# A change to a kernel

A Trainium2 kernel in Tile. Each change is traced through the code before it is run; then its result is given, and at the end why.

## The inputs

From the reference program:

~~~python
kernel_name = 'mk_gnn_ffn_d4_gnn_r32_64c004'
~~~

The reference program's inputs, by name, type and shape:

~~~text
x: float32 [3125, 256]
src: int32 [50000]
dst: int32 [50000]
edge_attr_4: float32 [50000, 4]
edge_attr_8: float32 [50000, 8]
L0_gnn_W: float32 [256, 256]
L0_gnn_a: float32 [512]
L0_ffn_router_w: float32 [32, 256]
L0_ffn_router_b: float32 [32]
L0_ffn_W1: float32 [32, 256, 64]
L0_ffn_b1: float32 [32, 64]
L0_ffn_W2: float32 [32, 64, 256]
L0_ffn_b2: float32 [32, 256]
L1_gnn_w1_s: float32 [64, 64]
L1_gnn_w1_v: float32 [64, 64]
L1_gnn_wsc_s: float32 [64, 64]
L1_gnn_wsc_v: float32 [64, 64]
L1_gnn_w2_s: float32 [128, 64]
L1_gnn_w2_v: float32 [128, 64]
L1_gnn_fc_w1: float32 [8, 64]
L1_gnn_fc_w2: float32 [64, 64]
L1_gnn_fc_w3: float32 [64, 256]
L1_gnn_g_s: float32 [64]
L1_gnn_g_v: float32 [64]
L1_ffn_router_w1: float32 [256, 128]
L1_ffn_router_b1: float32 [128]
L1_ffn_router_w2: float32 [128, 6]
L1_ffn_router_b2: float32 [6]
L1_ffn_expert_w1: float32 [6, 256, 256]
L1_ffn_expert_b1: float32 [6, 256]
L1_ffn_expert_w2: float32 [6, 256, 256]
L1_ffn_expert_b2: float32 [6, 256]
L1_ffn_expert_w3: float32 [6, 256, 256]
L1_ffn_expert_b3: float32 [6, 256]
L2_gnn_Wq: float32 [256, 256]
L2_gnn_bq: float32 [256]
L2_gnn_Wk: float32 [256, 256]
L2_gnn_bk: float32 [256]
L2_gnn_Wv: float32 [256, 256]
L2_gnn_bv: float32 [256]
L2_gnn_Wo: float32 [256, 256]
L2_gnn_bo: float32 [256]
L2_gnn_W1: float32 [256, 512]
L2_gnn_b1: float32 [512]
L2_gnn_W2: float32 [512, 256]
L2_gnn_b2: float32 [256]
L2_gnn_g1: float32 [256]
L2_gnn_be1: float32 [256]
L2_gnn_g2: float32 [256]
L2_gnn_be2: float32 [256]
L2_ffn_Wr: float32 [256, 8]
L2_ffn_br: float32 [8]
L2_ffn_W1: float32 [8, 256, 256]
L2_ffn_b1: float32 [8, 256]
L2_ffn_g1: float32 [8, 256]
L2_ffn_be1: float32 [8, 256]
L2_ffn_m1: float32 [8, 256]
L2_ffn_v1: float32 [8, 256]
L2_ffn_W2: float32 [8, 256, 256]
L2_ffn_b2: float32 [8, 256]
L2_ffn_g2: float32 [8, 256]
L2_ffn_be2: float32 [8, 256]
L2_ffn_m2: float32 [8, 256]
L2_ffn_v2: float32 [8, 256]
L2_ffn_Wo: float32 [8, 256, 256]
L2_ffn_bo: float32 [8, 256]
L3_gnn_W: float32 [4, 256, 64]
L3_gnn_att: float32 [4, 128]
L3_ffn_router_w: float32 [8, 256]
L3_ffn_w1: float32 [8, 256, 256]
L3_ffn_b1: float32 [8, 256]
L3_ffn_w2: float32 [8, 256, 256]
L3_ffn_b2: float32 [8, 256]
~~~

## The kernel

This version passes the check below. Parts that the changes do not touch are left out, as marked.

~~~python
import math
from contextlib import ExitStack
import numpy as np
import concourse.bass as bass
import concourse.tile as tile
from concourse import mybir
from concourse.masks import make_identity
F32 = mybir.dt.float32
BF16 = mybir.dt.bfloat16
I32 = mybir.dt.int32
U32 = mybir.dt.uint32
AF = mybir.ActivationFunctionType
OP = mybir.AluOpType
# ... lines 14 to 16 left out
P = 128
N = 3125
NT = 25
NP = NT * P
D = 256
E = 50000
ET = 392
# ... lines 24 to 29 left out
NH = 4
HD = 64
# ... lines 32 to 34 left out
class Net:
# ... lines 36 to 38 left out
    def pool(self, ctx, name, bufs=1, space=None):
        kw = {} if space is None else {"space": space}
        return ctx.enter_context(self.tc.tile_pool(name=name, bufs=bufs, **kw))
    def load(self, dst, src):
        self.nc.sync.dma_start(out=dst, in_=src)
    def rows(self, ap, n):
        return bass.AP(tensor=ap.tensor, offset=ap.offset, ap=[[0, P], [1, n]])
    def evac(self, dst, src):
        self.flip ^= 1
        if self.flip:
            self.nc.vector.tensor_copy(dst, src)
        else:
            self.nc.scalar.copy(dst, src)
# ... lines 52 to 58 left out
        mv = pool.tile([P, NT, 2], F32, name=f"mv_{key}")
# ... lines 60 to 67 left out
    def normalize(self, dst, src, st, t):
        mv, rstd = st
# ... lines 70 to 72 left out
    def transpose_rows(self, psum, dst, src, t, tag="tp"):
# ... lines 74 to 91 left out
        for t0 in range(0, NT, 4):
# ... lines 93 to 153 left out
            py = psum.tile([P, D], F32, name="py", bufs=2)
# ... lines 155 to 159 left out
            ph = psum.tile([P, 512], F32, name="ph", bufs=3)
# ... lines 161 to 170 left out
            py = psum.tile([P, D], F32, name="py", bufs=2)
# ... lines 172 to 176 left out
    def start(self, ctx):
# ... lines 178 to 198 left out
        self.before = const.tile([P, P], F32, name="before")
        nc.vector.tensor_scalar(self.before, before_i, 0.0, None, op0=OP.is_lt)
        dram = self.pool(ctx, "dram", 1, DRAM)
        self.count = dram.tile([ATT_DRAM + P, 1], F32, name="count")
        self.bias = dram.tile([NP, NP], F32, name="bias")
        self.ytab = dram.tile([NP, D], F32, name="ytab")
# ... lines 205 to 277 left out
    def gnn0(self, ctx):
# ... lines 279 to 287 left out
        with ExitStack() as c:
            tp = self.pool(c, "g0t")
            work = self.pool(c, "g0tw", 2)
            xT, _ = self.ln_T(c, tp, "g0")
            psum = self.pool(c, "g0tp", 2, PSUM)
            for t in range(NT):
                ph = psum.tile([P, D], F32, name="ph")
# ... lines 295 to 308 left out
        psum = self.pool(ctx, "g0p", 1, PSUM)
# ... lines 310 to 341 left out
    def ffn0(self, ctx):
# ... lines 343 to 366 left out
        xT, _ = self.ln_T(ctx, pool, "f0")
# ... lines 368 to 391 left out
        work = self.pool(ctx, "f0w", 1)
        psum = self.pool(ctx, "f0p", 1, PSUM)
# ... lines 394 to 399 left out
                ph = psum.tile([P, 512], F32, name="ph", bufs=3)
# ... lines 401 to 510 left out
        work = self.pool(c, "msw", 2)
        psum = self.pool(c, "msp", 1, PSUM)
# ... lines 513 to 603 left out
    def ffn1(self, ctx):
# ... lines 605 to 622 left out
        xT, _ = self.ln_T(ctx, pool, "f1")
        with ExitStack() as c:
# ... lines 625 to 628 left out
                ph = psum.tile([P, 512], F32, name="ph")
# ... lines 630 to 639 left out
            ww = tp.tile([P, NT, 2], F32, name="ww")
# ... lines 641 to 648 left out
        work = self.pool(ctx, "f1w", 2)
        psum = self.pool(ctx, "f1p", 2, PSUM)
# ... lines 651 to 670 left out
        nc.scalar.activation(s, s, AF.Exp, bias=b0, accum_out=den)
# ... lines 672 to 684 left out
        nc.vector.tensor_scalar(dst, pa, den, None, op0=OP.mult)
# ... lines 686 to 698 left out
    def gnn2(self, ctx):
# ... lines 700 to 715 left out
        with ExitStack() as c:
# ... lines 717 to 720 left out
            with ExitStack() as c2:
# ... lines 722 to 741 left out
                for b0, wd in BLOCKS:
                    hT = work.tile([P, 2, 512], F32, name="hT", bufs=2)
                    for t in range(b0 // P, (b0 + wd) // P):
                        o = t * P - b0
                        hn = work.tile([P, D], F32, name="hn")
# ... lines 747 to 759 left out
                            ph = psum.tile([P, 512], F32, name="ph")
# ... lines 761 to 770 left out
            for i in range(NT):
                bt = self.load_bias(work, i)
                hn = work.tile([P, NH, HD], F32, name="hn")
# ... lines 774 to 814 left out
        work = self.pool(ctx, "g2fw", 2)
        psum = self.pool(ctx, "g2fp", 2, PSUM)
# ... lines 817 to 822 left out
        for b0, wd in BLOCKS:
            hT = work.tile([P, 2, 512], F32, name="hT")
            ts = range(b0 // P, (b0 + wd) // P)
            for t in ts:
                o = t * P - b0
                hn = work.tile([P, D], F32, name="hn", bufs=3)
# ... lines 829 to 839 left out
                ph = psum.tile([P, 512], F32, name="ph")
# ... lines 841 to 847 left out
                py = psum.tile([P, D], F32, name="py")
# ... lines 849 to 851 left out
    def ffn2(self, ctx):
# ... lines 853 to 860 left out
        for b, g, be, m, v in (("b1", "g1", "be1", "m1", "v1"), ("b2", "g2", "be2", "m2", "v2")):
            shift, scale, be, m, v = col(b), col(g), col(be), col(m), col(v)
# ... lines 863 to 875 left out
        xT, _ = self.ln_T(ctx, pool, "f2")
# ... lines 877 to 883 left out
        work = self.pool(ctx, "f2w", 2)
        psum = self.pool(ctx, "f2p", 2, PSUM)
# ... lines 886 to 900 left out
    def gnn3(self, ctx):
# ... lines 902 to 906 left out
        with ExitStack() as c:
# ... lines 908 to 912 left out
            at = tp.tile([P, 2, NH, HD], F32, name="at")
# ... lines 914 to 919 left out
            xT, _ = self.ln_T(c, tp, "g3")
# ... lines 921 to 939 left out
        work = self.pool(ctx, "g3w", 2)
        psum = self.pool(ctx, "g3p", 1, PSUM)
# ... lines 942 to 965 left out
    def ffn3(self, ctx):
# ... lines 967 to 977 left out
        with ExitStack() as c:
# ... lines 979 to 989 left out
            ww = tp.tile([P, NT, 2], F32, name="ww")
# ... lines 991 to 998 left out
        work = self.pool(ctx, "f3w", 2)
        psum = self.pool(ctx, "f3p", 2, PSUM)
# ... lines 1001 to 1027 left out
NB = 25
BN = 125
# ... lines 1030 to 1038 left out
XG = 5
ECH = 391
STAGES = ((98, 0, 3), (196, 3, 6), (270, 6, 9), (330, 9, 11), (370, 11, 13), (ECH, 13, CAP))
FILL = 14
PS = (slice(0, 112), slice(112, BN))
# ... lines 1044 to 1046 left out
SYNC = mybir.DependencyInfo(mybir.DependencyClass.Sync, mybir.DependencyReason.DATA)
class Fast:
# ... lines 1049 to 1052 left out
    def pool(self, ctx, name, bufs=1, space=None):
        kw = {} if space is None else {"space": space}
        return ctx.enter_context(self.tc.tile_pool(name=name, bufs=bufs, **kw))
    def load(self, dst, src):
        self.nc.sync.dma_start(out=dst, in_=src)
# ... lines 1058 to 1060 left out
    def rows(self, ap, n, off=0):
        return bass.AP(tensor=ap.tensor, offset=ap.offset + off, ap=[[0, P], [1, n]])
    def evac(self, dst, src):
        self.flip ^= 1
        if self.flip:
            self.nc.vector.tensor_copy(dst, src)
        else:
            self.nc.scalar.copy(dst, src)
# ... lines 1069 to 1203 left out
    def meta_rows(self, meta, pool):
# ... lines 1205 to 1207 left out
        for n in ("src", "dst"):
            i = pool.tile([P, ET], I32, name=f"{n}i")
            self.load(i, self.a[n])
            f.append(pool.tile([P, ET], F32, name=f"{n}f"))
# ... lines 1212 to 1221 left out
    def places(self, work, psum, k0, k1):
        nc = self.nc
        for c0 in range(k0, k1, 19):
# ... lines 1225 to 1229 left out
            pp = psum.tile([P, 19, 26], F32, name="ps", bufs=2)[:, :n, :]
# ... lines 1231 to 1234 left out
            ps = work.tile([P, 19], F32, name="pps", bufs=2)[:, :n]
            nc.vector.tensor_reduce(ps, pf, AX.X, OP.add)
            nc.vector.tensor_copy(self.pos[:, c0 : c0 + n], ps)
    def hrows(self, tp, work, psum, srow):
# ... lines 1239 to 1243 left out
        rs = self.rsqrt_v(tp, v, "h")
        mr = tp.tile([P, NB], F32, name="hmr")
# ... lines 1246 to 1253 left out
            pw = psum.tile([P, 258], F32, name="ph", bufs=2)
# ... lines 1255 to 1258 left out
            pa = psum.tile([P, 258], F32, name="ph", bufs=2)
# ... lines 1260 to 1275 left out
            ph = psum.tile([P, 258], F32, name="ph", bufs=2)
# ... lines 1277 to 1284 left out
        pt = psum.tile([P, 258], F32, name="ph", bufs=2)
# ... lines 1286 to 1335 left out
    def gnn0(self, ctx):
# ... lines 1337 to 1353 left out
        work = self.pool(ctx, "g0w", 2)
# ... lines 1355 to 1358 left out
        def bucket(i, b):
            _, s0, s1 = STAGES[i]
# ... lines 1361 to 1363 left out
            ld = nc.sync.dma_start(
                out=rd[:, :n, :], in_=self.list[r0 : r0 + n * P, :HEAD].rearrange("(p c) f -> p c f", c=n))
            tc.declare_no_dep(ld.ins, group=f"late{i}", reason="rows behind these slots")
            for st in before[i]:
                tc.add_manual_dep(ld.ins, st, SYNC, reason="the rows of these slots")
# ... lines 1369 to 1384 left out
            pa = bp.tile([P, 258], F32, name="ps", bufs=deep["pa"])
# ... lines 1386 to 1408 left out
        before, sent = {}, []
        def loads(g):
            e0 = g * 8 * P
            at = win.tile([16, 4 * P], F32, name="at", bufs=2)
# ... lines 1413 to 1430 left out
            nc.tensor.matmul(p1, self.w1, S.pop(("at", g)), start=True, stop=True)
# ... lines 1432 to 1447 left out
        def send(g, c0):
# ... lines 1449 to 1458 left out
                ph = wpsum.tile([P, 258], F32, name="ph", bufs=2)
# ... lines 1460 to 1465 left out
            for c in range(2):
                nc.scalar.activation(wv[:, c, 1::2, :], pv[:, c, 1::2, :], AF.Copy,
                                     scale=self.meta[:, k0 + 4 * c, 2:3])
# ... lines 1469 to 1491 left out
        todo, live, routes = [], [], []
        npad = self.pad.shape[1]
        self.places(win, wpsum, 0, 16)
        rows = self.hrows(pool, win, wpsum, srow)
        for i in range(NW + 3):
# ... lines 1497 to 1505 left out
            for c0 in range(4):
# ... lines 1507 to 1514 left out
                if len(todo) + len(live):
                    live = self.advance(todo, live, 1 if c0 < 3 or len(todo) > 25 else 0)
# ... lines 1517 to 1520 left out
        while live:
            live = self.advance(todo, live, 0)
# ... lines 1523 to 1526 left out
        while todo or live or routes:
            live = self.advance(todo, live, 1)
            if routes and next(routes[0], self) is self:
                routes.pop(0)
    def advance(self, todo, live, n):
        live = live + [todo.pop(0) for _ in range(min(n, len(todo)))]
        return [t for t in live if next(t, self) is not self]
# ... lines 1534 to 1541 left out
        for _ in range(3):
# ... lines 1543 to 1551 left out
        nc.vector.tensor_scalar(dst, dst, big, None, op0=OP.add)
        nc.vector.tensor_scalar(dst, dst, big, None, op0=OP.subtract)
# ... lines 1554 to 1563 left out
    def norm_rows(self, work, t0, key):
        nc = self.nc
        mv = work.tile([P, XG, 2], F32, name=f"{key}mv", bufs=2)
# ... lines 1567 to 1573 left out
    def put_rows(self, table, t0, rows):
        self.nc.sync.dma_start(out=table[t0 * P : (t0 + XG) * P].rearrange("(t p) f -> p t f", p=P), in_=rows)
# ... lines 1576 to 1594 left out
    def route0(self, work, psum, t0):
        nc, tc = self.nc, self.tc
        mv, rs = self.norm_rows(work, t0, "r0")
# ... lines 1598 to 1600 left out
        mr = work.tile([P, XG], F32, name="mr0", bufs=2)
        nc.vector.scalar_tensor_tensor(mr, mv[:, :, 0], -1.0, rs, op0=OP.mult, op1=OP.mult)
        pl = psum.tile([P, XG, 32], F32, name="pa", bufs=1)
        for k in range(XG):
            xk = xn[:, k, :]
            nc.scalar.activation(xk, self.x[t0 + k], AF.Identity, bias=mr[:, k : k + 1], scale=rs[:, k : k + 1])
# ... lines 1607 to 1610 left out
            nc.scalar.copy(xT, pt)
# ... lines 1612 to 1615 left out
        self.put_rows(self.xt0, t0, xn)
# ... lines 1617 to 1639 left out
        for k in range(XG):
# ... lines 1641 to 1643 left out
            tc.declare_no_dep(st.ins, group="ids0", reason="other rows")
            tc.add_to_no_dep_group("ids0", st.ins)
            self.last0.append(st.ins.name)
    def ffn0(self, ctx):
# ... lines 1648 to 1650 left out
        psum = self.pool(ctx, "f0p", 2, PSUM)
        work = self.pool(ctx, "f0w", 3)
        ytab = self.dram.tile([T0 * P, D], F32, name="y0")
# ... lines 1654 to 1659 left out
        nc.vector.tensor_tensor(tst, tend, nt, OP.subtract)
        nc.vector.tensor_scalar(tst, tst, float(P), None, op0=OP.mult)
        idt = pool.tile([T0, P], F32, name="idt")
        ld = nc.gpsimd.indirect_dma_start(
            out=idt, out_offset=None, in_=self.ids0.rearrange("(r p) o -> r (p o)", p=P),
            in_offset=bass.IndirectOffsetOnAxis(ap=lx, axis=0))
        for n in self.last0[-24:]:
            tc.add_manual_dep(ld.ins, n, SYNC, reason="the nodes' rows")
# ... lines 1668 to 1678 left out
        for k in range(3):
            h = pool.tile([65, P], F32, name=f"hT{k}")
            nc.vector.memset(h[64:65], 1.0)
            hT.append(h)
        for i in range(T0):
# ... lines 1684 to 1696 left out
            ph = psum.tile([64, P], F32, name="ph", bufs=2)
# ... lines 1698 to 1700 left out
            nc.scalar.activation(h[:64], ph, AF.Relu, bias=w[:64, 384:385])
            py = psum.tile([P, D], F32, name="py", bufs=2)
# ... lines 1703 to 1705 left out
            nc.scalar.dma_start(out=ytab[i * P : (i + 1) * P, :], in_=y)
        live = []
        for t in range(NB):
            g = work.tile([P, D], F32, name="g", bufs=6)
            nc.gpsimd.indirect_dma_start(
                out=g[:BN], out_offset=None, in_=ytab,
                in_offset=bass.IndirectOffsetOnAxis(ap=yi[:BN, t : t + 1], axis=0))
            nc.vector.tensor_tensor(self.x[t][:BN], self.x[t][:BN], g[:BN], OP.add)
            if t % XG == XG - 1 and STOP > 1:
                live.append(self.pre1(work, psum, t - XG + 1))
            live = self.advance([], live, 0)
        while live:
            live = self.advance([], live, 0)
    def start1(self, pool):
# ... lines 1720 to 1723 left out
        for i, (ws, wv) in enumerate((("L1_gnn_w1_s", "L1_gnn_w1_v"), ("L1_gnn_wsc_s", "L1_gnn_wsc_v"))):
# ... lines 1725 to 1739 left out
    def pre1(self, work, psum, t0):
        nc = self.nc
        mv, rs = self.norm_rows(work, t0, "p1")
        yield
        yt = work.tile([P, XG, D], F32, name="yt", bufs=2)
        for k in range(XG):
            x = self.x[t0 + k]
            xn = work.tile([P, D], F32, name="xn1", bufs=3)
            m, r = mv[:, k, 0:1], rs[:, k : k + 1]
            nc.vector.tensor_scalar(xn[:, :64], x[:, :64], m, r, op0=OP.subtract, op1=OP.mult)
            nc.vector.tensor_scalar(
                xn[:, 64:].rearrange("p (d u) -> p d u", d=3), x[:, 64:].rearrange("p (u d) -> p d u", d=3),
                m, r, op0=OP.subtract, op1=OP.mult)
# ... lines 1753 to 1757 left out
            po = psum.tile([P, 2, 2, P], F32, name="py", bufs=2)
            for j in range(2):
                nc.tensor.matmul(po[:, j], xT[:, j, :], self.blk[:, j], start=True, stop=True)
            nc.scalar.copy(yt[:, k, :].rearrange("p (j f) -> p j f", j=2), po[:, :, 0, :])
            nc.scalar.copy(self.sc[:, t0 + k, :].rearrange("p (j f) -> p j f", j=2), po[:, :, 1, :])
            yield
        self.put_rows(self.y1, t0, yt)
# ... lines 1765 to 1770 left out
    def gnn1(self, ctx):
        nc, a, tc = self.nc, self.a, self.tc
        PARTS = ((0, 6), (6, 12), (12, CAP))
        work = self.pool(ctx, "g1w", 2)
        psum = self.pool(ctx, "g1p", 2, PSUM)
        pool = self.pool(ctx, "g1q")
        msg = []
        for k in range(2):
            m = pool.tile([P, 6, 514], F32, name=f"msg{k}")
            nc.gpsimd.memset(m[:, :, 512:], 1.0)
            msg.append(m)
# ... lines 1782 to 1805 left out
        def products(b, part):
# ... lines 1807 to 1814 left out
            mv = m[:, :n, :512].rearrange("p c (j k u) -> p c j k u", j=2, k=4)
            nc.vector.tensor_tensor(mv[:, :, :, 0, :], w[:, :, 0, :, :],
                                    y[:, :, 0:1, :].to_broadcast([P, n, 2, 64]), OP.mult)
            for j in range(2):
                nc.vector.tensor_tensor(mv[:, :, j, 1:, :], y[:, :, 1:, :],
# ... lines 1820 to 1823 left out
            for c in range(n):
                for d in range(3):
                    nc.scalar.activation(s[:, c, d, :], s[:, c, 3, :], AF.Copy,
                                         scale=rd[:, c, 3 + d : 4 + d])
# ... lines 1828 to 1843 left out
        def mid(b):
# ... lines 1845 to 1848 left out
            nc.scalar.copy(m[:BN, 0, :64], pa[:BN, :64])
            nc.scalar.copy(m[:BN, 1:, 64:], pa[:BN, 64:256].rearrange("p (d u) -> p d u", d=3))
            nc.scalar.copy(m[:BN, 1:, :64], pb[:BN, :, 0, :])
            nc.scalar.copy(m[:BN, 0, 64:], pb[:BN, 0, 1, :])
# ... lines 1853 to 1857 left out
        def post(g):
# ... lines 1859 to 1862 left out
            for k in range(XG):
# ... lines 1864 to 1869 left out
                nc.scalar.copy(mT[:, :, :BN], pt[:, :, :BN])
# ... lines 1871 to 1875 left out
                for i, (lo, hi) in enumerate(((0, 64), (64, 256))):
                    junk = work.tile([P, 192], F32, name="junk")
                    nc.scalar.activation(junk[:BN, : hi - lo], o[:BN, k, lo:hi], AF.Square,
                                         scale=(hi - lo) ** -0.5, accum_out=ms[:BN, k, i : i + 1])
# ... lines 1880 to 1896 left out
            routes.append(self.route1(work, psum, g * XG))
        todo, live = [], []
# ... lines 1899 to 1903 left out
        for i, (b, part) in enumerate(steps):
# ... lines 1905 to 1910 left out
            if part[1] == CAP:
                mid(b)
                if b % XG == XG - 1:
                    todo.append(post(b // XG))
            live = self.advance(todo, live, 1)
# ... lines 1916 to 1918 left out
        while todo or live or routes or splits:
            live = self.advance(todo, live, 1)
# ... lines 1921 to 1924 left out
    GS = 256
    NG1 = 2 * N // GS + NE1
    EG = -(-N // GS)
    def route1_start(self, pool, work):
# ... lines 1929 to 1944 left out
        rows = n * self.EG + 1
# ... lines 1946 to 1952 left out
        self.last1 = []
        self.pack1 = self.dram.tile([n, P, 12 * D], F32, name="pack1")
    def split_experts(self, work, pack, names, n):
        nc, a = self.nc, self.a
        for e in range(n):
            for k, name in enumerate(names):
# ... lines 1959 to 1965 left out
    def route1(self, work, psum, t0):
        nc, tc = self.nc, self.tc
        n = self.NE1
        mv, rs = self.norm_rows(work, t0, "q1")
        yield
        xn = work.tile([P, XG, D], F32, name="xnq", bufs=1)
        for k in range(XG):
            xk = xn[:, k, :]
            nc.vector.tensor_scalar(xk, self.x[t0 + k], mv[:, k, 0:1], rs[:, k : k + 1],
                                    op0=OP.subtract, op1=OP.mult)
# ... lines 1976 to 1979 left out
            nc.scalar.copy(xT, pt[:, :2, :])
# ... lines 1981 to 1984 left out
            nc.scalar.activation(rT, pt[:, 2, :], AF.Relu, bias=self.rb1)
# ... lines 1986 to 1988 left out
        self.put_rows(self.xt1, t0, xn)
# ... lines 1990 to 2016 left out
        for k in range(XG):
            for i in range(2):
# ... lines 2019 to 2021 left out
                tc.declare_no_dep(st.ins, group="ids1", reason="other rows")
                tc.add_to_no_dep_group("ids1", st.ins)
                self.last1.append(st.ins.name)
            yield
    def tiles_of(self, pool, psum, cnt, n, size, most, rows, spare=None):
# ... lines 2027 to 2042 left out
        nc.vector.tensor_tensor(li, im, fi, OP.subtract)
        nc.vector.scalar_tensor_tensor(li, ei, float(rows), li, op0=OP.mult, op1=OP.add)
# ... lines 2045 to 2057 left out
    def ffn1(self, ctx):
# ... lines 2059 to 2061 left out
        psum = self.pool(ctx, "f1p", 2, PSUM)
        work = self.pool(ctx, "f1w", 3)
        ytab = self.dram.tile([2 * NB * P + NG1 * GS, D], F32, name="y1e")
# ... lines 2065 to 2068 left out
        eint, lx, _, _ = self.tiles_of(pool, psum, cnt, n, GS, NG1, self.EG, n * self.EG)
        idt = pool.tile([NG1, GS], F32, name="idt")
        ld = nc.gpsimd.indirect_dma_start(
            out=idt, out_offset=None, in_=self.ids1.rearrange("(r p) o -> r (p o)", p=GS),
            in_offset=bass.IndirectOffsetOnAxis(ap=lx, axis=0))
        for s in self.last1[-24:]:
            tc.add_manual_dep(ld.ins, s, SYNC, reason="the rows' places")
# ... lines 2076 to 2090 left out
        for i in range(NG1):
            for _ in range(3 if i > 2 else 0):
# ... lines 2093 to 2114 left out
            nc.scalar.copy(hr[:, 0], pt)
            nc.vector.tensor_tensor(hr[:, 1], pt, hr[:, 0], OP.subtract)
            for l in range(2):
                h = work.tile([P, 2, GS], F32, name="h", bufs=2)
                for m in range(2):
                    ph = psum.tile([P, GS], F32, name="ph", bufs=3)
# ... lines 2121 to 2126 left out
                    nc.scalar.activation(h[:, m, :], ph, AF.Relu, bias=bb[:, l, m : m + 1])
                hr = work.tile([P, 2, 2, GS], F32R, name=f"hr{l}", bufs=2)
                nc.scalar.copy(hr[:, 0], h)
                nc.vector.tensor_tensor(hr[:, 1], h, hr[:, 0], OP.subtract)
            y = work.tile([P, 2, D], F32, name="y")
            for j in range(2):
                py = psum.tile([P, D], F32, name="py", bufs=2)
# ... lines 2134 to 2140 left out
                st = nc.gpsimd.indirect_dma_start(
                    out=ytab, out_offset=bass.IndirectOffsetOnAxis(ap=si[:, j, i : i + 1], axis=0),
                    in_=y[:, j, :], in_offset=None)
                tc.declare_no_dep(st.ins, group="y1e", reason="other rows")
                tc.add_to_no_dep_group("y1e", st.ins)
                self.last1.append(st.ins.name)
            if i == 1:
# ... lines 2148 to 2154 left out
                nc.vector.tensor_tensor(p6, lg[:BN, :, :n], bc, OP.subtract)
                nc.scalar.activation(p6, p6, AF.Exp)
                nc.vector.tensor_reduce(m[:BN], p6, AX.X, OP.add)
                nc.vector.reciprocal(m[:BN], m[:BN])
                nc.vector.tensor_tensor(p6, p6, bc, OP.mult)
                sp = pool.tile([P, NB, 2, n], F32, name="sp")
                nc.vector.tensor_tensor(sp[:BN], pr[:BN, :, None, :n].to_broadcast([BN, NB, 2, n]),
                                        self.oh1[:BN], OP.mult)
                pp = pool.tile([P, NB, 2], F32, name="pp")
                nc.vector.tensor_reduce(pp[:BN], sp[:BN], AX.X, OP.add)
                ww = pool.tile([P, NB, 2], F32, name="ww")
                nc.vector.tensor_tensor(ww[:BN, :, 1], pp[:BN, :, 1], pp[:BN, :, 0], OP.subtract)
                nc.scalar.activation(ww[:BN, :, 1], ww[:BN, :, 1], AF.Exp)
# ... lines 2168 to 2187 stand in the diff
        K = self.KEYS
        cnt = work.tile([P, 54], F32, name="ocnt", bufs=1)
        nc.vector.memset(cnt, 0.0)
        nc.vector.tensor_copy(cnt[:, 1 : NW + 1], self.cnt)
        shift = work.tile([P, 4, P], F32, name="oshift", bufs=1)
        pd = psum.tile([P, NT], F32, name="pc", bufs=1)
        for i, (s, w) in enumerate(((32, 0), (-32, 1), (96, -1), (-96, 2))):
            nc.vector.tensor_scalar(shift[:, i, :], self.dif, float(-s), None, op0=OP.is_equal)
            nc.tensor.matmul(pd, shift[:, i, :], cnt[:, 1 + w : 1 + w + 2 * NT : 2], start=i == 0, stop=i == 3)
        vid = work.tile([P, NT], F32, name="ovid", bufs=1)
        nc.gpsimd.iota(vid, pattern=[[P, NT]], base=0, channel_multiplier=1, allow_small_or_imprecise_dtypes=True)
        row = work.tile([P, NT, 4], F32, name="orow", bufs=1)
# ... lines 2200 to 2217 left out
        nc.vector.tensor_tensor(cum, cum, tot, OP.subtract)
# ... lines 2219 to 2228 left out
        ph = psum.tile([P, K], F32, name="pc", bufs=1)
# ... lines 2230 to 2234 left out
        nc.vector.tensor_tensor(first, first, hist, OP.subtract)
# ... lines 2236 to 2239 left out
        for t0 in range(0, NT, 3):
            n = min(3, NT - t0)
            pr = psum.tile([P, 3, K], F32, name="py", bufs=2)
# ... lines 2243 to 2256 left out
        for t in range(NT):
# ... lines 2258 to 2260 left out
            tc.declare_no_dep(st.ins, group="ordt", reason="other rows")
            tc.add_to_no_dep_group("ordt", st.ins)
            last.append(st.ins.name)
# ... lines 2264 to 2294 left out
        ld = nc.sync.dma_start(out=self.ord, in_=ordt.rearrange("(t p) f -> p t f", p=P))
        for s in last[-24:]:
            tc.add_manual_dep(ld.ins, s, SYNC, reason="the order")
# ... lines 2298 to 2314 left out
    def order_start(self, pool):
# ... lines 2316 to 2320 left out
        self.xq = self.dram.tile([NB * P, 3 * D], F32, name="xq")
        self.kv = self.dram.tile([NB * P, 2 * D], F32, name="kv")
# ... lines 2323 to 2327 left out
    def bias_rows(self, work, dst, row, name, bufs):
# ... lines 2329 to 2331 left out
        for k in range(2):
            self.nc.sync.dma_start(out=dst[k : k + 1, :].bitcast(F32), in_=hl[:, k, :].bitcast(F32))
    def start2(self, pool, work, psum):
# ... lines 2335 to 2337 left out
        for i, n in enumerate("qkv"):
# ... lines 2339 to 2343 left out
        for i, n in enumerate(("g1", "be1")):
# ... lines 2345 to 2347 left out
            pb = psum.tile([P, D], F32, name="py", bufs=2)
# ... lines 2349 to 2351 left out
        nc.vector.tensor_scalar(row[:, :D], row[:, :D], 0.125, None, op0=OP.mult)
        yield
        for k in range(2):
            nc.vector.tensor_scalar(W[:, k], W[:, k], gb[:, 0, k : k + 1], None, op0=OP.mult)
        nc.vector.tensor_scalar(W[:, :, 0, :], W[:, :, 0, :], 0.125, None, op0=OP.mult)
        yield
        self.wqkv = pool.tile([P, 2, 2, 3, D], F32R, name="wqkv")
        self.split(self.wqkv[:, 0], self.wqkv[:, 1], W)
        self.bqkv = pool.tile([2, 3 * D], F32R, name="bqkv")
        self.bias_rows(work, self.bqkv, row, "bhl", 1)
        self.ones2 = pool.tile([2, P], F32R, name="ones2")
        nc.vector.memset(self.ones2.bitcast(F32), 1.0)
# ... lines 2364 to 2388 stand in the diff
                nc.tensor.transpose(pt[:, j, :P], hn[:, j * P : (j + 1) * P], self.ident)
# ... lines 2390 to 2396 stand in the diff
                    for j in range(2):
# ... lines 2398 to 2407 stand in the diff
    def start3(self):
        self.xs = self.dram.tile([NT * P, D], F32, name="xs")
        self.zt = self.dram.tile([NB * P, D + NH], F32, name="zt")
        self.where, self.chunk_tiles = {}, []
        first = 0
        for c, n in enumerate(self.SIZES):
            self.chunk_tiles.append(self.ORDER[first : first + n])
            for k in range(n):
                self.where[self.ORDER[first + k]] = c, k
            first += n
    def chunk_rows(self, table, c):
        first = sum(self.SIZES[:c])
# ... lines 2420 to 2422 left out
    def parts(self, hl, src):
        self.nc.scalar.copy(hl[:, 0], src)
        self.nc.vector.tensor_tensor(hl[:, 1], src, hl[:, 0], OP.subtract)
# ... lines 2426 to 2433 left out
    def norm_chunk(self, work, x, n):
        nc = self.nc
        mv = work.tile([P, self.CT, 2], F32, name="namv", bufs=1)
        for k in range(n):
            st = work.tile([P, 6], F32, name="bnst", bufs=4)
            nc.vector.bn_stats(st, x[:, k, :])
            nc.vector.bn_aggr(mv[:, k, :], st)
        v = work.tile([P, self.CT], F32, name="nav", bufs=1)
        nc.vector.tensor_scalar(v[:, :n], mv[:, :n, 1], EPS, None, op0=OP.add)
        return mv, self.rsqrt_v(work, v[:, :n], "na")
# ... lines 2444 to 2448 left out
    def norm_T(self, work, psum, x, mv, rs, k, hT):
        nc = self.nc
        hn = work.tile([P, D], F32, name="hn", bufs=2)
        nc.vector.tensor_scalar(hn, x[:, k, :], mv[:, k, 0:1], rs[:, k : k + 1], op0=OP.subtract, op1=OP.mult)
        pt = psum.tile([P, 2, P], F32, name="py", bufs=2)
        for j in range(2):
            nc.tensor.transpose(pt[:, j, :], hn[:, j * P : (j + 1) * P], self.ident)
        self.parts(hT[:, :, :, k * P : (k + 1) * P], pt)
        return hn
# ... lines 2458 to 2460 left out
            ph = psum.tile([P, 2 * P], F32, name="ph", bufs=3)
# ... lines 2462 to 2485 left out
    def weights(self, work, pack, e, l, name="we"):
# ... lines 2487 to 2489 left out
    def gnn2(self, ctx):
        nc, a, tc = self.nc, self.a, self.tc
        pool = self.pool(ctx, "g2")
        work = self.pool(ctx, "g2w", 2)
        psum = self.pool(ctx, "g2p", 2, PSUM)
# ... lines 2495 to 2503 left out
        for i, n in enumerate(("g2", "be2")):
            self.load(gb[:, i, :], a[f"L2_gnn_{n}"].rearrange("(k p) -> p k", p=P))
        self.load(b1, a["L2_gnn_b1"])
        pb = psum.tile([P, 2, P], F32, name="py", bufs=2)
# ... lines 2508 to 2536 left out
        def gathers(i):
            t, s0, s1 = steps[i]
            if s0 == 0:
                xg = work.tile([P, 3 * D], F32, name="xg", bufs=5)
                nc.gpsimd.indirect_dma_start(
                    out=xg, out_offset=None, in_=self.xq,
# ... lines 2543 to 2545 left out
            for s in range(s0, s1):
                nc.gpsimd.indirect_dma_start(
                    out=g[:, s - s0, :], out_offset=None, in_=self.kv,
# ... lines 2549 to 2588 left out
        def finish(t):
# ... lines 2590 to 2596 left out
            at = work.tile([P, D], F32, name="at", bufs=2)
            nc.vector.tensor_tensor(at.rearrange("p (h f) -> p h f", h=NH), pa.rearrange("p (h f) -> p h f", h=NH),
# ... lines 2599 to 2601 left out
            for j in range(2):
                nc.tensor.transpose(pt[:, j, :], at[:, j * P : (j + 1) * P], self.ident)
# ... lines 2604 to 2612 left out
            if k == self.SIZES[c] - 1:
                chunks.append(chunk(c))
        def chunk(c):
            xc, hh = XC.pop(c), HH.pop(c)
            n = self.SIZES[c]
            mv, rs = self.norm_chunk(work, hh, n)
            yield
            hT = self.xT_tile(work, n)
            for k in range(n):
                self.norm_T(work, psum, hh, mv, rs, k, hT)
# ... lines 2623 to 2626 left out
            for i in range(2):
                for t0 in pairs:
                    fs[t0, i] = self.hidden(
                        work, psum, lambda z, k, m: w[m // 2][:, z, k, m % 2 * P : (m % 2 + 1) * P], hT, t0, 2 * i,
                        lambda o, p, m: nc.scalar.activation(o, p, AF.Relu, bias=b1[:, m : m + 1]))
# ... lines 2632 to 2634 left out
                py = psum.tile([P, D], F32, name="py", bufs=2)
# ... lines 2636 to 2646 left out
    def softmax_slots(self, work, S, t, lg, mk):
# ... lines 2648 to 2653 left out
        nc.vector.tensor_tensor(lg, lg, m[:, None, :].to_broadcast([P, c, NH]), OP.subtract)
# ... lines 2655 to 2660 left out
    def edge_loop(self, ring, S, gathers, scores, soft, values, finish, chunks):
        steps = self.steps()
        live, pend, part = [], [], 0
        def value():
# ... lines 2665 to 2668 left out
            t, _, s1 = steps[j]
            if s1 == CAPS[t]:
                live.append(finish(t))
        def advance(n):
            live[:] = self.advance([], live, 0)
            for _ in range(n):
                if chunks and next(chunks[0], self) is self:
                    chunks.pop(0)
        for i in range(ring):
            gathers(i)
        left = {c: sum(-(-CAPS[t] // 4) for t in ts) for c, ts in enumerate(self.chunk_tiles)}
        for t in self.ORDER:
            n = -(-CAPS[t] // 4)
            c = self.where[t][0]
            for i in range(n):
                while ("g", part + i) not in S:
                    value()
                scores(part + i)
                for _ in range(4):
                    if pend:
                        value()
                advance(-(-self.chunk_steps // max(left[c] - 2, 1)))
                left[c] -= 1
            while pend:
# ... lines 2693 to 2696 left out
        while pend or live or chunks:
            if pend:
                value()
            advance(1)
    def start_f2(self, pool, work):
# ... lines 2702 to 2708 left out
        for b, g, be, m, v in (("b1", "g1", "be1", "m1", "v1"), ("b2", "g2", "be2", "m2", "v2")):
            shift, scale, be, m, v = col(b), col(g), col(be), col(m), col(v)
            nc.vector.tensor_scalar(v, v, BN_EPS, None, op0=OP.add)
            r = self.rsqrt_v(pool, v, f"f2{b}")
            nc.vector.tensor_tensor(scale, scale, r, OP.mult)
            nc.vector.tensor_tensor(shift, shift, m, OP.subtract)
            nc.vector.tensor_tensor(shift, shift, scale, OP.mult)
            nc.vector.tensor_tensor(shift, shift, be, OP.add)
            norm.append((scale, shift))
# ... lines 2718 to 2722 left out
        def f2(psum, xc, n):
            mv, rs = self.norm_chunk(work, xc, n)
            yield
            xT = self.xT_tile(work, n)
            for k in range(n):
                self.norm_T(work, psum, xc, mv, rs, k, xT)
# ... lines 2729 to 2734 left out
            def bn(l):
                sc, sf = norm[l]
                return lambda e: lambda o, i, m: nc.scalar.activation(
                    o, i, AF.Relu, bias=sf[:, 2 * e + m : 2 * e + m + 1], scale=sc[:, 2 * e + m : 2 * e + m + 1])
# ... lines 2739 to 2744 left out
        py = psum.tile([P, D], F32, name="py", bufs=2)
# ... lines 2746 to 2756 left out
        pl = psum.tile([P, n, 8], F32, name="py", bufs=2)
# ... lines 2758 to 2762 left out
    def softmax_chunk(self, work, lg, n):
# ... lines 2764 to 2767 left out
        nc.vector.tensor_tensor(lg, lg, bc, OP.subtract)
# ... lines 2769 to 2772 left out
    def bias_mix(self, work, psum, xc, cw, b, n):
        nc = self.nc
        for k in range(n):
            pt = psum.tile([P, 2, P], F32, name="py", bufs=2)
            nc.tensor.transpose(pt[:8, 0, :], cw[:, k, :], self.ident)
            wT = work.tile([8, P], F32, name="wT", bufs=2)
            nc.scalar.copy(wT, pt[:8, 0, :])
            py = psum.tile([P, D], F32, name="py", bufs=2)
# ... lines 2781 to 2783 left out
    def start_z(self, pool, work, psum):
        nc, a = self.nc, self.a
        W = pool.tile([P, 2, D + 2 * NH], F32, name="zW")
        at = work.tile([P, 2, NH, HD], F32, name="prod", bufs=3)
        for k in range(2):
            self.load(W[:, k, :D].rearrange("p (h f) -> p h f", h=NH),
                      a["L3_gnn_W"].rearrange("h (k p) f -> k p h f", p=P)[k])
            self.load(at[:, k], bass.AP(tensor=a["L3_gnn_att"].tensor, offset=a["L3_gnn_att"].offset + k * HD,
                                        ap=[[0, P], [2 * HD, NH], [1, HD]]))
        for i in range(2):
            pr = work.tile([P, 2, NH, HD], F32, name="prod", bufs=3)
            nc.vector.tensor_tensor(pr, W[:, :, :D].rearrange("p k (h f) -> p k h f", h=NH),
                                    at[:, i : i + 1].to_broadcast([P, 2, NH, HD]), OP.mult)
            nc.vector.tensor_reduce(W[:, :, D + i * NH : D + (i + 1) * NH], pr, AX.X, OP.add)
        def z3(psum, xc, c):
            n = self.SIZES[c]
            mv, rs = self.norm_chunk(work, xc, n)
            yield
            for k, t in enumerate(self.chunk_tiles[c]):
                hn = work.tile([P, D], F32, name="hn", bufs=2)
                nc.vector.tensor_scalar(hn, xc[:, k, :], mv[:, k, 0:1], rs[:, k : k + 1],
                                        op0=OP.subtract, op1=OP.mult)
                pt = psum.tile([P, 2, P], F32, name="py", bufs=2)
                for j in range(2):
                    nc.tensor.transpose(pt[:, j, :], hn[:, j * P : (j + 1) * P], self.ident)
                hT = work.tile([P, 2, P], F32, name="hT", bufs=2)
                nc.scalar.copy(hT, pt)
                ph = psum.tile([P, D + 2 * NH], F32, name="ph", bufs=3)
# ... lines 2812 to 2814 left out
                nc.scalar.copy(zr, ph[:, : D + NH])
# ... lines 2816 to 2819 left out
                self.tc.declare_no_dep(st.ins, group="zt", reason="other rows")
                self.tc.add_to_no_dep_group("zt", st.ins)
                self.lastz.append(st.ins.name)
                yield
        return z3
    def gnn3(self, ctx):
        nc, a, tc = self.nc, self.a, self.tc
        pool = self.pool(ctx, "g3")
        work = self.pool(ctx, "g3w", 2)
        psum = self.pool(ctx, "g3p", 2, PSUM)
# ... lines 2830 to 2833 left out
        def gathers(i):
            t, s0, s1 = steps[i]
            g = work.tile([P, 4, D + NH], F32, name="zg", bufs=12)
            for s in range(s0, s1):
                ld = nc.gpsimd.indirect_dma_start(
                    out=g[:, s - s0, :], out_offset=None, in_=self.zt,
                    in_offset=bass.IndirectOffsetOnAxis(ap=self.srow[:, OFFS[t] + s : OFFS[t] + s + 1], axis=0))
                if i == 0 and s == 0:
                    for n in self.lastz[-24:]:
                        tc.add_manual_dep(ld.ins, n, SYNC, reason="the rows")
# ... lines 2844 to 2874 left out
        def finish(t):
# ... lines 2876 to 2881 left out
            at = work.tile([P, D], F32, name="at", bufs=2)
            nc.vector.tensor_tensor(at.rearrange("p (h f) -> p h f", h=NH), pa.rearrange("p (h f) -> p h f", h=NH),
                                    r[:, :, None].to_broadcast([P, NH, HD]), OP.mult)
            yield
            nc.gpsimd.tensor_tensor(XC[c][:, k, :], XC[c][:, k, :], at, OP.add)
            if k == self.SIZES[c] - 1:
                chunks.append(chunk(c))
        def chunk(c):
# ... lines 2890 to 2892 left out
            for k, t in enumerate(self.chunk_tiles[c]):
# ... lines 2894 to 2897 left out
                tc.declare_no_dep(st.ins, group="out", reason="other rows")
                tc.add_to_no_dep_group("out", st.ins)
                yield
        self.edge_loop(12, S, gathers, scores, soft, values, finish, chunks)
    def start_f3(self, pool, work):
# ... lines 2903 to 2909 left out
        def f3(psum, xc, n):
            mv, rs = self.norm_chunk(work, xc, n)
            yield
            xT = self.xT_tile(work, n)
            for k in range(n):
                hn = self.norm_T(work, psum, xc, mv, rs, k, xT)
                nc.gpsimd.tensor_tensor(xc[:, k, :], xc[:, k, :], hn, OP.add)
# ... lines 2917 to 2932 left out
            ww = work.tile([P, n, 2], F32, name="ww", bufs=1)
            nc.vector.tensor_tensor(ww, m8[:, :, :2], r[:, :, None].to_broadcast([P, n, 2]), OP.mult)
# ... lines 2935 to 2937 left out
            nc.vector.tensor_tensor(sel, sel, ww[:, :, :, None].to_broadcast([P, n, 2, ne]), OP.mult)
# ... lines 2939 to 2942 left out
            def gelu(e):
                return lambda o, i, m: nc.scalar.activation(o, i, AF.Gelu, bias=b1[:, 2 * e + m : 2 * e + m + 1])
            yield from self.experts(work, psum, xT, xc, cw, n, ne, self.pack3, [gelu])
        return f3
class Slow(Net):
# ... lines 2948 to 2951 left out
    def start(self, ctx, key):
# ... lines 2953 to 2956 left out
        self.before = const.tile([P, P], F32, name="before")
        nc.vector.tensor_scalar(self.before, self.F.dif, 0.0, None, op0=OP.is_lt)
        dram = self.pool(ctx, f"{key}dram", 1, DRAM)
        self.count = dram.tile([ATT_DRAM + P, 1], F32, name="count")
        self.bias = dram.tile([NP, NP], F32, name="bias")
        self.ytab = dram.tile([NP, D], F32, name="ytab")
        self.acc = [dram.tile([NP + P, D + 1], F32, name=f"acc{k}") for k in range(2)]
        self.hmid = dram.tile([NP, D], F32, name="hmid")
    def pieces(self, t):
        v, end = t * P, min(N, (t + 1) * P)
        while v < end:
# ... lines 2968 to 3120 left out
    rows = np.where(v < N, v + v // BN * (P - BN), (v - N) // 3 * BN + v - N + BN)
# ... lines 3122 to 3142 left out
~~~

## The check

Each version is built for the chip and then run in the instruction-level simulator with its race detector on. The run must end, and the outputs must be finite and agree with the reference within bounds. A version can fail by a data race, a semaphore race, a deadlock, NaN or inf, wrong values, a read of memory that it has not written, or a refusal by the build. The simulator fills memory that was never written with NaN and refuses most reads of bytes that still belong to an earlier tile. Tile gives a tile its slot at its first write; tiles of one tag take their slots in the order in which the code first writes them, while other ready work may be reordered; a deadlock over slots is found when the kernel is built.

## Change 1, to the kernel above

~~~diff
--- before.py
+++ after.py
@@ -2168,20 +2168,22 @@
                 nc.vector.tensor_scalar(ww[:BN, :, 0], ww[:BN, :, 1], 1.0, None, op0=OP.add)
                 nc.vector.reciprocal(ww[:BN, :, 0], ww[:BN, :, 0])
                 nc.vector.tensor_tensor(ww[:BN, :, 1], ww[:BN, :, 1], ww[:BN, :, 0], OP.mult)
-        for t0 in range(0, NB, XG):
-            g = work.tile([P, XG, 2, D], F32, name="g", bufs=1)
-            rows = ytab[2 * t0 * P : 2 * (t0 + XG) * P].rearrange("(t p k) f -> p t k f", p=P, k=2)
+        live = []
+        for t in range(NB):
+            g = work.tile([P, 2, D], F32, name="g", bufs=4)
+            rows = ytab[2 * t * P : 2 * (t + 1) * P].rearrange("(p k) f -> p k f", k=2)
             for ps in PS:
                 ld = nc.sync.dma_start(out=g[ps], in_=rows[ps])
                 for s in self.last1[-24:]:
                     tc.add_manual_dep(ld.ins, s, SYNC, reason="the results")
-            for k in range(XG):
-                for i in range(2):
-                    x = self.x[t0 + k][:BN]
-                    nc.vector.scalar_tensor_tensor(x, g[:BN, k, i, :], ww[:BN, t0 + k, i : i + 1], x,
-                                                   op0=OP.mult, op1=OP.add)
-            for _ in self.pre2(work, psum, t0):
-                pass
+            x = self.x[t][:BN]
+            for i in range(2):
+                nc.vector.scalar_tensor_tensor(x, g[:BN, i, :], ww[:BN, t, i : i + 1], x, op0=OP.mult, op1=OP.add)
+            if t % XG == XG - 1:
+                live.append(self.pre2(work, psum, t - XG + 1))
+            live = self.advance([], live, 0)
+        while live:
+            live = self.advance([], live, 0)
     KEYS = 66
     def order(self, work, psum):
         nc, a, tc = self.nc, self.a, self.tc
@@ -2364,25 +2366,30 @@
     def pre2(self, work, psum, t0):
         nc = self.nc
         mv, rs = self.norm_rows(work, t0, "p2")
-        xq = work.tile([P, XG, 3 * D], F32, name="xqt", bufs=1)
-        kv = work.tile([P, XG, 2 * D], F32, name="kvt", bufs=1)
+        mr = work.tile([P, XG], F32, name="p2mr", bufs=2)
+        nc.vector.scalar_tensor_tensor(mr, mv[:, :, 0], -1.0, rs, op0=OP.mult, op1=OP.mult)
         mv2 = work.tile([P, XG, 2], F32, name="p2mv2", bufs=2)
+        yield
+        rows = []
         for k in range(XG):
-            h = xq[:, k, D : 2 * D]
-            nc.gpsimd.tensor_copy(xq[:, k, :D], self.x[t0 + k])
-            nc.vector.tensor_scalar(h, self.x[t0 + k], mv[:, k, 0:1], rs[:, k : k + 1],
-                                    op0=OP.subtract, op1=OP.mult)
+            xq = work.tile([P, 3 * D], F32, name="xqt", bufs=XG + 2)
+            rows.append(xq)
+            h = xq[:, D : 2 * D]
+            nc.gpsimd.tensor_copy(xq[:, :D], self.x[t0 + k])
+            nc.scalar.activation(h, self.x[t0 + k], AF.Identity, bias=mr[:, k : k + 1], scale=rs[:, k : k + 1])
             st = work.tile([P, 6], F32, name="bnst", bufs=4)
             nc.vector.bn_stats(st, h)
             nc.vector.bn_aggr(mv2[:, k, :], st)
-        yield
+            yield
         v = work.tile([P, XG], F32, name="p2v2", bufs=2)
         nc.vector.tensor_scalar(v, mv2[:, :, 1], EPS, None, op0=OP.add)
         rs2 = self.rsqrt_v(work, v, "p2b")
         yield
         for k in range(XG):
+            xq = rows[k]
+            kv = work.tile([P, 2 * D], F32, name="kvt", bufs=3)
             hn = work.tile([P, D], F32, name="hn2", bufs=2)
-            nc.vector.tensor_scalar(hn, xq[:, k, D : 2 * D], mv2[:, k, 0:1], rs2[:, k : k + 1],
+            nc.vector.tensor_scalar(hn, xq[:, D : 2 * D], mv2[:, k, 0:1], rs2[:, k : k + 1],
                                     op0=OP.subtract, op1=OP.mult)
             pt = psum.tile([P, 2, 256], F32, name="pt", bufs=2)
             for j in range(2):
@@ -2390,7 +2397,7 @@
             hT = work.tile([P, 2, 2, P], F32R, name="hT2", bufs=2)
             nc.scalar.copy(hT[:, 0], pt[:, :, :P])
             nc.vector.tensor_tensor(hT[:, 1], pt[:, :, :P], hT[:, 0], OP.subtract)
-            for i, dst in enumerate((xq[:, k, 2 * D :], kv[:, k, :D], kv[:, k, D:])):
+            for i, dst in enumerate((xq[:, 2 * D :], kv[:, :D], kv[:, D:])):
                 ph = psum.tile([P, D], F32, name="ph", bufs=3)
                 q = 0
                 for z, w in ((0, 0), (1, 0), (0, 1)):
@@ -2398,10 +2405,14 @@
                         nc.tensor.matmul(ph, hT[:, z, j, :], self.wqkv[:, w, j, i, :], start=q == 0, stop=False)
                         q += 1
                 nc.tensor.matmul(ph, self.ones2, self.bqkv[:, i * D : (i + 1) * D], start=False, stop=True)
-                self.evac(dst, ph)
+                if i == 1:
+                    nc.vector.tensor_copy(dst, ph)
+                else:
+                    nc.scalar.copy(dst, ph)
+            at = slice((t0 + k) * P, (t0 + k + 1) * P)
+            self.load(self.kv[at], kv)
+            self.load(self.xq[at], xq)
             yield
-        self.put_rows(self.kv, t0, kv)
-        self.put_rows(self.xq, t0, xq)
     ORDER = tuple(range(NT - 1, -1, -1))
     SIZES = (3, 4, 4, 4, 4, 4, 2)
     CT = 4
~~~

### Trace

1. The diff, in order.
   - `ffn1` tail: five-tile loads become per-tile loads. Tag `g` goes from [P,5,2,256] bufs=1 to [P,2,256] bufs=4. `pre2` generators go into `live` and are stepped once per tile.
   - `pre2` head: adds `p2mr` (bufs=2) and a `yield`. `xqt` becomes [P,768] bufs=7, created per k. The normalize moves from VectorE to a ScalarE Identity, and there is a `yield` per k.
   - `pre2` second loop: `xq = rows[k]`, and `kvt` becomes [P,512] bufs=3. Slices lose their k index.
   - Evacuation: `evac` is replaced by VectorE for i=1 and ScalarE otherwise.
   - Stores: two `put_rows` per group become two `load` calls per tile into `self.kv[at]` and `self.xq[at]`.

2. Addresses of the `g` load. The old view `(t p k) f -> p t k f` puts partition p, tile t0+t', half k at row 2·((t0+t')·128+p)+k. The new slice starts at 2·t·128 and uses `(p k) f`, giving 2·t·128+2p+k, the same row. 256 rows with k=2 infer p=128. For t=24 the slice ends at row 6400 = 2·NB·P, inside `ytab`'s 2·NB·P + NG1·GS rows.

3. Coverage of `g`. `PS` is slice(0,112) and slice(112,125). The reads are `g[:BN, i, :]`, partitions 0 to 124, both halves. Every byte read was loaded. The `self.last1[-24:]` manual dependencies are still added to every load, so no wait is dropped with the removed block.

4. Does `pre2` see finished x? At t=4 all of x[0..4] have both `scalar_tensor_tensor` updates emitted before the generator is appended, and its body starts only at the following `advance`. At t=24 the same holds for x[20..24]. Later updates touch x[t] of later groups only, so a delayed generator still reads its own group's final values.

5. Generator schedule. One `pre2` takes: step 1 head; steps 2 to 6, first loop k=0..4; step 7, `rs2`; steps 8 to 12, second loop; step 13 ends. Group A starts at t=4, B at t=9, C at t=14. So A's first loop is t=5..9, `rs2` t=10, second loop t=11..15, end t=16. Three generators can be live, stepped oldest first.

6. Can seven `xqt` slots run out? A0..A4 are first written at t=5..9, B0 at t=10 and B1 at t=11: seven tiles. B2 at t=12 needs A0, whose last access is its store at t=11. B3 at t=13 needs A1 (t=12); B4 at t=14 needs A2 (t=13); C0 at t=15 needs A3 (t=14); C1 at t=16 needs A4 (t=15); C2 at t=17 needs B0, stored at t=16. Each release comes earlier in the code than the write needing it, and the same phase repeats every five tiles. After t=24 the `while live` loop keeps the same one-step pace. The slot cycle does not form.

7. `p2mv2` has two slots while three groups can be live. The third group's `tile()` call is at t=14, but its first write, `bn_aggr(mv2[:, k, :], st)`, is at t=15. A's last read of its own `mv2`, in `hn` for k=4, is also at t=15. `advance` walks `live` in order, so A's read is emitted before C's write. C waits on A, and A needs nothing from C. Tight, but it closes.

8. The other values held across yields.
   - `mr` and `rs` for A are last read at t=9 (step 6, A first). B's are written at t=9 afterwards, so even one slot would be ordered.
   - `mv` is now read only in step 1.
   - `rs2` of A is last read at t=15 before B's step 7 at t=15.
   - The bodies of `norm_rows` and `rsqrt_v` are left out; with those orders their slot counts do not matter, given tags that follow the key passed.
   - `kvt`, `hn2`, `hT2`, `bnst`, `pt` and `ph` start and end inside one step.

9. `g` slots: allocation t+4 needs release of tile t, whose two VectorE reads are emitted in its own trip. The sync queue carries g loads and row stores. Could a g load waiting for a slot block a store needed to free it? The g slot frees on VectorE reads of x and `g`, emitted earlier and not dependent on later stores. Sequences stay backward in program order.

10. Legality of the ScalarE normalize. `bias=mr[:, k : k + 1], scale=rs[:, k : k + 1]` are [P,1] SBUF operands, which the Trainium skill's ScalarE page allows as per-partition pointers. The formula rs·x + (−mean·rs) equals (x−mean)·rs. `mr` comes from `mv[:, :, 0]` times −1 times `rs`, shape [P,5], the same instruction that `route0` prints. Fp32 rounding differs only slightly.

11. Pad partitions 125 to 127 of x: the old code also read full `self.x[t0 + k]` on GpSimd and VectorE, and the change reads no further bytes. `mr` covers all 128 partitions from `mv` and `rs`, which the old `tensor_scalar` read at full height too.

12. `xqt` completeness before its store. Columns 0:256 come from the GpSimd copy, 256:512 from the activation, 512:768 from i=0. `kvt` 0:256 comes from i=1 and 256:512 from i=2. `load` stores 128 full rows. `rows` here is a local list inside `pre2`, so it hides nothing used there. Evacuations read PSUM on VectorE and ScalarE only, as the PSUM page requires.

13. DRAM stores. `self.kv[at]` for tile t covers rows t·128 to t·128+127; `put_rows` sent `(t p)` to the same rows. All 25 tiles are stored, so `gnn2`'s gathers find every row. The new stores are not put in a no-dependency group, so Tile orders the gathers of `self.kv` and `self.xq` after them. Some gather lines are left out.

14. Space. `g` 10240 to 8192 bytes, `xqt` 15360 to 21504, `kvt` 10240 to 6144, `p2mr` two padded 32-byte slots: −2048 + 6144 − 4096 + 64 = +64 bytes. The pool total cannot be formed from the printed lines. PSUM shapes and bufs do not change.

15. Names. `live` in `ffn1` is new at the printed tail, and the function ends right after it. `advance([], live, 0)` pops nothing and drops finished generators, because a bare `yield` gives None, never `self`.

16. Weighing. No fault was found. The riskiest access is C's first `mv2` write at t=15 against A's last read; it is closed by `return [t for t in live if next(t, self) is not self]`, which steps A before C. The remaining doubt is the 64 bytes and the unseen helpers. The forecast is that the version passes.

Verdict before the run: it passes the check (chance of passing: 88 in 100).

### Result

The version passed the check.

## Why change 1 passed

A near version produced NaN or inf:

~~~text
NonfiniteError: y1e_21522 has 1536 nan elements, 2.34375%
~~~

From that version to this one:

~~~diff
--- before.py
+++ after.py
@@ -2173,7 +2173,8 @@
             g = work.tile([P, 2, D], F32, name="g", bufs=4)
             rows = ytab[2 * t * P : 2 * (t + 1) * P].rearrange("(p k) f -> p k f", k=2)
-            ld = nc.sync.dma_start(out=g, in_=rows)
-            for s in self.last1[-24:]:
-                tc.add_manual_dep(ld.ins, s, SYNC, reason="the results")
+            for ps in PS:
+                ld = nc.sync.dma_start(out=g[ps], in_=rows[ps])
+                for s in self.last1[-24:]:
+                    tc.add_manual_dep(ld.ins, s, SYNC, reason="the results")
             x = self.x[t][:BN]
             for i in range(2):
~~~

The easiest break is the source of the per-tile load. `rows` spans all 128 nodes of a tile, 256 rows of `ytab`, but a tile holds only `BN = 125` nodes. The results reach `ytab` by indirect stores through `si`; the lines that build `si` are left out, so it is likely that no store targets the two rows of each of partitions 125 to 127.

`for ps in PS:` keeps the load right: the slices 0 to 111 and 112 to 124 read exactly the 125 node partitions, and the two `scalar_tensor_tensor` updates read only `g[:BN, i, :]`. The block this change replaces held the same `PS` split.

The near version loads `out=g, in_=rows` whole. The message names `y1e`, the name of the `ytab` tile, with 1536 NaN elements. That is 3 partitions × 2 halves × 256 = 1536, and 1536 of 128 × 512 = 65536 is 2.34375%. So the load itself is refused for its source, although no later line reads those three partitions. The message and the code decide this: unwritten memory holds NaN, and a DMA that reads it is caught.

On a chip. No chip run of this version is shown, and a pass in the simulator leaves that open.

The trace in hindsight. The forecast was right. Step 3 decided the risky load, but only on the destination side: "Every byte read was loaded" is true of `g`, while the near version's failure lies in the source. The trace never asked whether every `ytab` row the DMA reads has been written.

Recounted: A's first loop at t=5 to 9, `rs2` at t=10, second loop to t=15; B2 as the eighth `xqt` tile; the 64-byte space sum.

Steps 8, 13 and 14 rested partly on left-out lines: `norm_rows` and `rsqrt_v`, the gathers, the pool total. The pass settles, for the check, that the pool fits, the slots form no cycle and the gathers are ordered.

To carry over. When a change re-tiles a load from a DRAM table with padded rows, check which source rows the DMA itself reads against the rows that were written; slicing only the later compute does not protect the load.
